# A change to a kernel

A Trainium2 kernel in raw Bass. Each change is traced through the code before it is run; then its result is given, and at the end why.

## The kernel

This version passes the check below.

~~~python
from contextlib import ExitStack
import numpy as np
import concourse.bass as bass
from concourse import mybir
P = 128
QUAD = 32
TILES_PER_PAIR = 2
CHUNK = 4
GROUP = 4
GROUPS_PER_UNIT = 16
def dlrm_tower(nc, table, dense, ids, W1, b1, W2, b2, W3, out):
    fp32, int32 = mybir.dt.float32, mybir.dt.int32
    ALU, ACT = mybir.AluOpType, mybir.ActivationFunctionType
    B, F = ids.shape
    D = dense.shape[1]
    N1, N2 = W2.shape
    V = F + 1
    KT = -(-F // 4)
    last_rows = (F - 4 * (KT - 1)) * QUAD
    PAIRS = B // (P * TILES_PER_PAIR)
    NS = P * TILES_PER_PAIR
    UNITS = P // (GROUP * GROUPS_PER_UNIT)
    CHUNKS = -(-V // CHUNK)
    C1, C2 = N1 // P, N2 // P
    first_pair_row = D + F
    last_dense_row = first_pair_row + F * (F - 1) // 2
    DMA = 16
    evacs = [(CHUNKS + 1) // 2, CHUNKS // 2]
    with ExitStack() as ctx:
        def sb(name, shape, dt=fp32):
            return ctx.enter_context(nc.sbuf_tensor(name, shape, dt))
        def sem(name):
            return ctx.enter_context(nc.semaphore(name))
        ids_sb = sb("ids_sb", [P, TILES_PER_PAIR, F], int32)
        rows = sb("rows", [P, TILES_PER_PAIR, V, D])
        vecs_t = sb("vecs_t", [D, TILES_PER_PAIR, P, QUAD])
        dense_t = sb("dense_t", [D, NS])
        dots = sb("dots", [P, KT, NS])
        h1 = sb("h1", [P, C1, NS])
        h2 = sb("h2", [P, C2, NS])
        y = sb("y", [1, B])
        w_dots = sb("w_dots", [P, KT, N1])
        w_dense = sb("w_dense", [D, 2, N1])
        w2 = sb("w2", [P, C1, N2])
        w3 = sb("w3", [P, C2])
        bias1 = sb("bias1", [P, C1])
        bias2 = sb("bias2", [P, C2])
        ident = sb("ident", [P, P])
        chunk_ps = [ctx.enter_context(nc.psum_tensor(f"chunk_ps{b}", [P, CHUNK, P], fp32)) for b in range(2)]
        gram_ps = ctx.enter_context(nc.psum_tensor("gram_ps", [P, GROUPS_PER_UNIT, P], fp32))
        mlp_ps = [ctx.enter_context(nc.psum_tensor(f"mlp_ps{b}", [P, 2, NS], fp32)) for b in range(2)]
        ids_landed = [sem(f"ids_landed{h}") for h in range(TILES_PER_PAIR)]
        dense_landed = [sem(f"dense_landed{h}") for h in range(TILES_PER_PAIR)]
        rows_landed = [sem(f"rows_landed{h}") for h in range(TILES_PER_PAIR)]
        gathers_begun = sem("gathers_begun")
        weights_landed = sem("weights_landed")
        w_dots_zeroed = sem("w_dots_zeroed")
        w_dense_landed = sem("w_dense_landed")
        w_dense_summed = sem("w_dense_summed")
        ident_zeroed = sem("ident_zeroed")
        ident_ready = sem("ident_ready")
        pads_zeroed = sem("pads_zeroed")
        transposed = [sem(f"transposed{b}") for b in range(2)]
        chunk_moved = [sem(f"chunk_moved{b}") for b in range(2)]
        gram_ready = sem("gram_ready")
        dots_moved = [sem(f"dots_moved{e}") for e in range(2)]
        layer1_ready = [sem(f"layer1_ready{b}") for b in range(2)]
        h1_ready = [sem(f"h1_ready{b}") for b in range(2)]
        layer2_ready = [sem(f"layer2_ready{b}") for b in range(2)]
        h2_ready = [sem(f"h2_ready{b}") for b in range(2)]
        y_ps_ready = sem("y_ps_ready")
        y_moved = sem("y_moved")
        out_written = sem("out_written")
        ids_of = ids.rearrange("(i h p) f -> i h p f", h=TILES_PER_PAIR, p=P)
        dense_of = dense.rearrange("(i h p) d -> i h p d", h=TILES_PER_PAIR, p=P)
        def slot_used(i, h):
            return (i * TILES_PER_PAIR + h - TILES_PER_PAIR + 1) * evacs[0]
        def move_chunk(engine_copy, b, c, h):
            n = min(CHUNK, V - CHUNK * c)
            if c == CHUNKS - 1:
                engine_copy(dense_t[:, h * P:(h + 1) * P], chunk_ps[b][:, n - 1, :])
            return engine_copy(vecs_t[:, h, :, CHUNK * c:CHUNK * c + n].rearrange("d s v -> d v s"),
                               chunk_ps[b][:, 0:n, :])
        def move_dots(engine_copy, blocks, h, u):
            at = h * P + u * GROUP * GROUPS_PER_UNIT
            for s in blocks:
                for q in range(4):
                    n = len(range(q, F, 4))
                    last = engine_copy(
                        dots[q * QUAD:(q + 1) * QUAD, 0:n, at + s:at + GROUP * GROUPS_PER_UNIT:GROUP]
                        .rearrange("f k g -> f g k"),
                        gram_ps[s * QUAD:(s + 1) * QUAD, :, s * F + q:(s + 1) * F:4])
            return last
        block = ctx.enter_context(nc.Block())
        @block.sync
        def _(sp):
            for h in range(TILES_PER_PAIR):
                sp.dma_start(ids_sb[:, h, :], ids_of[0, h]).then_inc(ids_landed[h], DMA)
                sp.dma_start(rows[:, h, F, :], dense_of[0, h]).then_inc(dense_landed[h], DMA)
            with sp.Fori(1, PAIRS) as i:
                for h in range(TILES_PER_PAIR):
                    sp.wait_ge(rows_landed[h], i * (F * DMA))
                    sp.dma_start(ids_sb[:, h, :], ids_of[bass.ds(i, 1), h].rearrange("o p f -> (o p) f")).then_inc(ids_landed[h], DMA)
                    sp.wait_ge(transposed[0], slot_used(i, h))
                    sp.dma_start(rows[:, h, F, :], dense_of[bass.ds(i, 1), h].rearrange("o p d -> (o p) d")).then_inc(dense_landed[h], DMA)
            sp.wait_ge(y_moved, PAIRS)
            sp.dma_start(out.rearrange("b o -> o b"), y[:], allow_slow_non_contiguous=True).then_inc(out_written, DMA)
            sp.wait_ge(out_written, DMA)
        @block.gpsimd
        def _(pool):
            nc.gpsimd.memset(ident[:], 0.0).then_inc(ident_zeroed, 1)
            pool.wait_ge(ident_zeroed, 1)
            nc.gpsimd.affine_select(out=ident[:], in_=ident[:], compare_op=ALU.not_equal, fill=1.0,
                                    base=0, pattern=[[-1, P]], channel_multiplier=1).then_inc(ident_ready, 1)
            def gather(h):
                for f in range(F):
                    nc.gpsimd.indirect_dma_start(
                        out=rows[:, h, f, :], out_offset=None, in_=table[f],
                        in_offset=bass.IndirectOffsetOnAxis(ap=ids_sb[:, h, f:f + 1], axis=0),
                    ).then_inc(rows_landed[h], DMA)
            for h in range(TILES_PER_PAIR):
                pool.wait_ge(ids_landed[h], DMA)
                gather(h)
            with pool.Fori(1, PAIRS) as i:
                for h in range(TILES_PER_PAIR):
                    pool.wait_ge(ids_landed[h], (i + 1) * DMA)
                    pool.wait_ge(transposed[0], slot_used(i, h))
                    pool.sem_inc(gathers_begun, 1)
                    gather(h)
        @block.scalar
        def _(act):
            def copy(out_ap, in_ap):
                return nc.scalar.activation(out_ap, in_ap, ACT.Copy)
            act.dma_start(w_dense[:, 0, :], W1[0:D, :]).then_inc(w_dense_landed, DMA)
            act.dma_start(w_dense[:, 1, :], W1[last_dense_row:last_dense_row + D, :]).then_inc(w_dense_landed, DMA)
            act.dma_start(w2[:], W2.rearrange("(c p) n -> p c n", p=P)).then_inc(weights_landed, DMA)
            act.dma_start(w3[:], W3.rearrange("(c p) o -> p (c o)", p=P), allow_slow_non_contiguous=True).then_inc(weights_landed, DMA)
            act.dma_start(bias1[:], b1.rearrange("(c p) -> p c", p=P), allow_slow_non_contiguous=True).then_inc(weights_landed, DMA)
            act.dma_start(bias2[:], b2.rearrange("(c p) -> p c", p=P), allow_slow_non_contiguous=True).then_inc(weights_landed, DMA)
            act.wait_ge(w_dots_zeroed, 1)
            row = first_pair_row
            for g in range(F - 1):
                at, n = (g % 4) * QUAD, F - 1 - g
                act.dma_start(w_dots[at + g + 1:at + F, g // 4, :], W1[row:row + n, :]).then_inc(weights_landed, DMA)
                row += n
            for q in range(4):
                at, n = q * QUAD + F, len(range(q, F, 4))
                act.dma_start(w_dots[at:at + 1, 0:n, :],
                              W1[D + q:D + F:4, :].rearrange("(o k) n -> o k n", o=1)).then_inc(weights_landed, DMA)
            with act.Fori(0, PAIRS) as i:
                for h in range(TILES_PER_PAIR):
                    for c in range(1, CHUNKS, 2):
                        act.wait_ge(transposed[1], (i * TILES_PER_PAIR + h) * evacs[1] + c // 2 + 1)
                        move_chunk(copy, 1, c, h).then_inc(chunk_moved[1], 1)
                    for u in range(UNITS):
                        act.wait_ge(gram_ready, (i * TILES_PER_PAIR + h) * UNITS + u + 1)
                        move_dots(copy, (2, 3), h, u).then_inc(dots_moved[1], 1)
                act.wait_ge(layer1_ready[1], i + 1)
                for c in range(2, 4):
                    last = nc.scalar.activation(h1[:, c, :], mlp_ps[1][:, c - 2, :], ACT.Relu, bias=bias1[:, c:c + 1])
                last.then_inc(h1_ready[1], 1)
                act.wait_ge(layer2_ready[1], i + 1)
                nc.scalar.activation(h2[:, 1, :], mlp_ps[1][:, 0, :], ACT.Relu, bias=bias2[:, 1:2]).then_inc(h2_ready[1], 1)
        @block.vector
        def _(dve):
            nc.vector.memset(w_dots[:], 0.0).then_inc(w_dots_zeroed, 1)
            nc.vector.memset(vecs_t[:, :, :, V:QUAD], 0.0).then_inc(pads_zeroed, 1)
            dve.wait_ge(w_dense_landed, 2 * DMA)
            nc.vector.tensor_tensor(w_dense[:, 0, :], w_dense[:, 0, :], w_dense[:, 1, :], ALU.add).then_inc(w_dense_summed, 1)
            dve.wait_ge(weights_landed, (4 + F - 1 + 4) * DMA)
            with dve.Fori(0, PAIRS) as i:
                for h in range(TILES_PER_PAIR):
                    for c in range(0, CHUNKS, 2):
                        dve.wait_ge(transposed[0], (i * TILES_PER_PAIR + h) * evacs[0] + c // 2 + 1)
                        move_chunk(nc.vector.tensor_copy, 0, c, h).then_inc(chunk_moved[0], 1)
                    for u in range(UNITS):
                        dve.wait_ge(gram_ready, (i * TILES_PER_PAIR + h) * UNITS + u + 1)
                        move_dots(nc.vector.tensor_copy, (0, 1), h, u).then_inc(dots_moved[0], 1)
                dve.wait_ge(layer1_ready[0], i + 1)
                for c in range(2):
                    last = nc.vector.tensor_scalar(h1[:, c, :], mlp_ps[0][:, c, :], bias1[:, c:c + 1], 0.0, ALU.add, ALU.max)
                last.then_inc(h1_ready[0], 1)
                dve.wait_ge(layer2_ready[0], i + 1)
                nc.vector.tensor_scalar(h2[:, 0, :], mlp_ps[0][:, 0, :], bias2[:, 0:1], 0.0, ALU.add, ALU.max).then_inc(h2_ready[0], 1)
                dve.wait_ge(y_ps_ready, i + 1)
                nc.vector.tensor_scalar(y[:, bass.ds(i * NS, NS)], mlp_ps[0][0:1, 1, :], 1.0, None, ALU.mult).then_inc(y_moved, 1)
        @block.tensor
        def _(pe):
            pe.wait_ge(ident_ready, 1)
            pe.wait_ge(pads_zeroed, 1)
            pe.wait_ge(w_dense_summed, 1)
            pe.wait_ge(weights_landed, (4 + F - 1 + 4) * DMA)
            with pe.Fori(0, PAIRS) as i:
                for h in range(TILES_PER_PAIR):
                    tile = i * TILES_PER_PAIR + h
                    pe.wait_ge(rows_landed[h], (i + 1) * (F * DMA))
                    pe.wait_ge(dense_landed[h], (i + 1) * DMA)
                    for c in range(CHUNKS):
                        b = c % 2
                        if c >= 2:
                            pe.wait_ge(chunk_moved[b], tile * evacs[b] + c // 2)
                        for v in range(CHUNK * c, min(V, CHUNK * (c + 1))):
                            last = nc.tensor.transpose(chunk_ps[b][:, v - CHUNK * c, :], rows[:, h, v, :], ident[:])
                        last.then_inc(transposed[b], 1)
                    for b in range(2):
                        pe.wait_ge(chunk_moved[b], tile * evacs[b] + evacs[b])
                    for u in range(UNITS):
                        if (h, u) != (0, 0):
                            for e in range(2):
                                pe.wait_ge(dots_moved[e], tile * UNITS + u)
                        for n in range(GROUPS_PER_UNIT):
                            at = (u * GROUPS_PER_UNIT + n) * GROUP
                            last = nc.tensor.matmul(
                                gram_ps[:, n, 0:GROUP * F].rearrange("p (s g) -> p s g", s=GROUP),
                                vecs_t[:, h, at:at + GROUP, :].rearrange("d s v -> d (s v)"),
                                vecs_t[:, h, at:at + GROUP, 0:F], start=True, stop=True)
                        last.then_inc(gram_ready, 1)
                for e in range(2):
                    pe.wait_ge(dots_moved[e], (i + 1) * (TILES_PER_PAIR * UNITS))
                for c in range(C1):
                    to, cols = mlp_ps[c // 2][:, c % 2, :], slice(c * P, (c + 1) * P)
                    nc.tensor.matmul(to, w_dense[:, 0, cols], dense_t[:], start=True, stop=False)
                    for k in range(KT):
                        n = last_rows if k == KT - 1 else P
                        last = nc.tensor.matmul(to, w_dots[0:n, k, cols], dots[0:n, k, :], start=False, stop=(k == KT - 1))
                    if c % 2:
                        last.then_inc(layer1_ready[c // 2], 1)
                for b in range(2):
                    pe.wait_ge(h1_ready[b], i + 1)
                for m in range(C2):
                    for c in range(C1):
                        last = nc.tensor.matmul(mlp_ps[m][:, 0, :], w2[:, c, m * P:(m + 1) * P], h1[:, c, :],
                                                start=(c == 0), stop=(c == C1 - 1))
                    last.then_inc(layer2_ready[m], 1)
                for b in range(2):
                    pe.wait_ge(h2_ready[b], i + 1)
                for m in range(C2):
                    last = nc.tensor.matmul(mlp_ps[0][0:1, 1, :], w3[:, m:m + 1], h2[:, m, :],
                                            start=(m == 0), stop=(m == C2 - 1))
                last.then_inc(y_ps_ready, 1)
def kernel(**inputs):
    import concourse.bacc as bacc
    from concourse.bass_utils import run_bass_kernel_spmd
    nc = bacc.Bacc("TRN2", target_bir_lowering=False, num_devices=1)
    arrays, aps = {}, {}
    for name, a in inputs.items():
        a = np.ascontiguousarray(a)
        arrays[f"in_{name}"] = a
        aps[name] = nc.dram_tensor(f"in_{name}", a.shape, mybir.dt.from_np(a.dtype), kind="ExternalInput").ap()
    B, F = inputs["ids"].shape
    out = nc.dram_tensor("out_y", (B, 1), mybir.dt.float32, kind="ExternalOutput").ap()
    dlrm_tower(nc, [aps[f"tbl_{f}"] for f in range(F)], aps["r_dense_features"], aps["ids"],
               aps["W_top1"], aps["b_top1"], aps["W_top2"], aps["b_top2"], aps["W_top3"], out)
    return run_bass_kernel_spmd(nc, [arrays], core_ids=[0]).results[0]["out_y"]
~~~

## The check

Each version is built for the chip and then run in the instruction-level simulator with its race detector on. The run must end, and the outputs must be finite and agree with the reference within bounds. A version can fail by a data race, a semaphore race, a deadlock, NaN or inf, wrong values, a read of memory that it has not written, or a refusal by the build. The simulator fills memory that was never written with NaN and refuses most reads of bytes that still belong to an earlier tile.

## Change 1, to the kernel above

~~~diff
--- before.py
+++ after.py
@@ -4,12 +4,23 @@
 from concourse import mybir
 P = 128
 QUAD = 32
-TILES_PER_PAIR = 2
+TILES = 2
 CHUNK = 4
 GROUP = 4
 GROUPS_PER_UNIT = 16
-def dlrm_tower(nc, table, dense, ids, W1, b1, W2, b2, W3, out):
-    fp32, int32 = mybir.dt.float32, mybir.dt.int32
+ROWS_AT_MOST = 1024
+ON_CHIP = (9, 14, 15, 16, 24, 25)
+DMA = 16
+def runs_of(vectors):
+    runs = []
+    for n, v in enumerate(vectors):
+        if runs and v == runs[-1][0] + runs[-1][1]:
+            runs[-1][1] += 1
+        else:
+            runs.append([v, 1, n])
+    return runs
+def dlrm_tower(nc, table, dense, ids, ids_t, W1, b1, W2, b2, W3, out):
+    fp32, fp32r, int32 = mybir.dt.float32, mybir.dt.float32r, mybir.dt.int32
     ALU, ACT = mybir.AluOpType, mybir.ActivationFunctionType
     B, F = ids.shape
     D = dense.shape[1]
@@ -17,23 +28,44 @@
     V = F + 1
     KT = -(-F // 4)
     last_rows = (F - 4 * (KT - 1)) * QUAD
-    PAIRS = B // (P * TILES_PER_PAIR)
-    NS = P * TILES_PER_PAIR
+    NS = P * TILES
+    PAIRS = B // NS
     UNITS = P // (GROUP * GROUPS_PER_UNIT)
-    CHUNKS = -(-V // CHUNK)
     C1, C2 = N1 // P, N2 // P
     first_pair_row = D + F
     last_dense_row = first_pair_row + F * (F - 1) // 2
-    DMA = 16
-    evacs = [(CHUNKS + 1) // 2, CHUNKS // 2]
+    WEIGHT_DMAS = 4 + (F - 1) + 4
+    gathered = [f for f in range(F) if f not in ON_CHIP]
+    sources = gathered + [F]
+    G, X = len(gathered), len(ON_CHIP)
+    TR = table[ON_CHIP[0]].shape[0]
+    M = ROWS_AT_MOST // P
+    TP = TR // M
+    assert all(table[f].shape[0] == TR for f in ON_CHIP) and TP * M == TR
+    chunks = [[0, 1, 2, 3], [4, 5, 6, 7], [10, 11, 12, 13], [17, 18, 19, 20], [21, 22, 23], [8, F]]
+    CHUNKS = len(chunks)
+    assert sorted(sum(chunks, [])) == sources and CHUNKS == X
+    fills = [(kind, n) for n in range(X) for kind in ("table", "tile 0")] + [("tile 1", n) for n in range(CHUNKS)]
+    PER_BANK = len(fills) // 2
+    assert len(fills) % 2 == 0
+    DOT_BLOCKS = {0: (0,), 1: (1, 2, 3)}
+    def fill_no(kind, n):
+        at = fills.index((kind, n))
+        return at % 2, at // 2
     with ExitStack() as ctx:
         def sb(name, shape, dt=fp32):
             return ctx.enter_context(nc.sbuf_tensor(name, shape, dt))
         def sem(name):
             return ctx.enter_context(nc.semaphore(name))
-        ids_sb = sb("ids_sb", [P, TILES_PER_PAIR, F], int32)
-        rows = sb("rows", [P, TILES_PER_PAIR, V, D])
-        vecs_t = sb("vecs_t", [D, TILES_PER_PAIR, P, QUAD])
+        ids_sb = sb("ids_sb", [P, TILES, F], int32)
+        ids_wide = sb("ids_wide", [TP, X, NS], int32)
+        row_id = sb("row_id", [TP, M], int32)
+        onehot = sb("onehot", [TP, 2, M, NS], fp32r)
+        table_hi = sb("table_hi", [TP, X, M, D], fp32r)
+        table_lo = sb("table_lo", [TP, X, M, D], fp32r)
+        rows = sb("rows", [P, TILES, len(sources), D])
+        vecs_hi = sb("vecs_hi", [D, NS, QUAD], fp32r)
+        vecs_lo = sb("vecs_lo", [D, NS, QUAD], fp32r)
         dense_t = sb("dense_t", [D, NS])
         dots = sb("dots", [P, KT, NS])
         h1 = sb("h1", [P, C1, NS])
@@ -46,22 +78,32 @@
         bias1 = sb("bias1", [P, C1])
         bias2 = sb("bias2", [P, C2])
         ident = sb("ident", [P, P])
-        chunk_ps = [ctx.enter_context(nc.psum_tensor(f"chunk_ps{b}", [P, CHUNK, P], fp32)) for b in range(2)]
+        staging = [dots[0:TP, 0:M * D // NS, :], h1[0:TP, 0:M * D // NS, :]]
+        fill_ps = [ctx.enter_context(nc.psum_tensor(f"fill_ps{b}", [P, CHUNK * P], fp32)) for b in range(2)]
         gram_ps = ctx.enter_context(nc.psum_tensor("gram_ps", [P, GROUPS_PER_UNIT, P], fp32))
         mlp_ps = [ctx.enter_context(nc.psum_tensor(f"mlp_ps{b}", [P, 2, NS], fp32)) for b in range(2)]
-        ids_landed = [sem(f"ids_landed{h}") for h in range(TILES_PER_PAIR)]
-        dense_landed = [sem(f"dense_landed{h}") for h in range(TILES_PER_PAIR)]
-        rows_landed = [sem(f"rows_landed{h}") for h in range(TILES_PER_PAIR)]
+        by_vector = [fill_ps[b][:].rearrange("d (v s) -> d v s", s=P) for b in range(2)]
+        by_part = [fill_ps[b][:].rearrange("d (a s) -> d a s", s=NS) for b in range(2)]
+        ids_landed = [sem(f"ids_landed{h}") for h in range(TILES)]
+        dense_landed = [sem(f"dense_landed{h}") for h in range(TILES)]
+        rows_landed = [sem(f"rows_landed{h}") for h in range(TILES)]
         gathers_begun = sem("gathers_begun")
+        ids_wide_landed = sem("ids_wide_landed")
+        table_landed = [sem(f"table_landed{s}") for s in range(2)]
+        table_hi_ready = sem("table_hi_ready")
+        table_lo_ready = sem("table_lo_ready")
         weights_landed = sem("weights_landed")
         w_dots_zeroed = sem("w_dots_zeroed")
         w_dense_landed = sem("w_dense_landed")
         w_dense_summed = sem("w_dense_summed")
         ident_zeroed = sem("ident_zeroed")
         ident_ready = sem("ident_ready")
+        row_id_ready = sem("row_id_ready")
         pads_zeroed = sem("pads_zeroed")
-        transposed = [sem(f"transposed{b}") for b in range(2)]
-        chunk_moved = [sem(f"chunk_moved{b}") for b in range(2)]
+        onehot_ready = sem("onehot_ready")
+        filled = [sem(f"filled{b}") for b in range(2)]
+        hi_moved = [sem(f"hi_moved{b}") for b in range(2)]
+        lo_moved = [sem(f"lo_moved{b}") for b in range(2)]
         gram_ready = sem("gram_ready")
         dots_moved = [sem(f"dots_moved{e}") for e in range(2)]
         layer1_ready = [sem(f"layer1_ready{b}") for b in range(2)]
@@ -71,22 +113,23 @@
         y_ps_ready = sem("y_ps_ready")
         y_moved = sem("y_moved")
         out_written = sem("out_written")
-        ids_of = ids.rearrange("(i h p) f -> i h p f", h=TILES_PER_PAIR, p=P)
-        dense_of = dense.rearrange("(i h p) d -> i h p d", h=TILES_PER_PAIR, p=P)
-        def slot_used(i, h):
-            return (i * TILES_PER_PAIR + h - TILES_PER_PAIR + 1) * evacs[0]
-        def move_chunk(engine_copy, b, c, h):
-            n = min(CHUNK, V - CHUNK * c)
-            if c == CHUNKS - 1:
-                engine_copy(dense_t[:, h * P:(h + 1) * P], chunk_ps[b][:, n - 1, :])
-            return engine_copy(vecs_t[:, h, :, CHUNK * c:CHUNK * c + n].rearrange("d s v -> d v s"),
-                               chunk_ps[b][:, 0:n, :])
-        def move_dots(engine_copy, blocks, h, u):
+        ids_of = ids.rearrange("(i h p) f -> i h p f", h=TILES, p=P)
+        dense_of = dense.rearrange("(i h p) d -> i h p d", h=TILES, p=P)
+        def moves_of(kind, n):
+            b, _ = fill_no(kind, n)
+            if kind == "table":
+                f = ON_CHIP[n]
+                return [(None, lambda vecs: vecs[:, :, f])]
+            h = int(kind[-1])
+            return [(by_vector[b][:, at:at + m, :],
+                     lambda vecs, f=f, m=m: vecs[:, h * P:(h + 1) * P, f:f + m].rearrange("d s v -> d v s"))
+                    for f, m, at in runs_of(chunks[n])]
+        def move_dots(copy, blocks, h, u):
             at = h * P + u * GROUP * GROUPS_PER_UNIT
             for s in blocks:
                 for q in range(4):
                     n = len(range(q, F, 4))
-                    last = engine_copy(
+                    last = copy(
                         dots[q * QUAD:(q + 1) * QUAD, 0:n, at + s:at + GROUP * GROUPS_PER_UNIT:GROUP]
                         .rearrange("f k g -> f g k"),
                         gram_ps[s * QUAD:(s + 1) * QUAD, :, s * F + q:(s + 1) * F:4])
@@ -94,15 +137,41 @@
         block = ctx.enter_context(nc.Block())
         @block.sync
         def _(sp):
-            for h in range(TILES_PER_PAIR):
+            for h in range(TILES):
                 sp.dma_start(ids_sb[:, h, :], ids_of[0, h]).then_inc(ids_landed[h], DMA)
-                sp.dma_start(rows[:, h, F, :], dense_of[0, h]).then_inc(dense_landed[h], DMA)
+            sp.dma_start(ids_wide[:], ids_t[:, 0:NS].partition_broadcast(TP)).then_inc(ids_wide_landed, DMA)
+            for h in range(TILES):
+                sp.dma_start(rows[:, h, G, :], dense_of[0, h]).then_inc(dense_landed[h], DMA)
+            for x, f in enumerate(ON_CHIP):
+                if x >= 2:
+                    sp.wait_ge(table_lo_ready, x - 1)
+                sp.dma_start(staging[x % 2].rearrange("p a b -> p (a b)"),
+                             table[f].rearrange("(p m) d -> p (m d)", m=M)).then_inc(table_landed[x % 2], DMA)
+            sp.dma_start(w_dense[:, 0, :], W1[0:D, :]).then_inc(w_dense_landed, DMA)
+            sp.dma_start(w_dense[:, 1, :], W1[last_dense_row:last_dense_row + D, :]).then_inc(w_dense_landed, DMA)
+            sp.dma_start(w2[:], W2.rearrange("(c p) n -> p c n", p=P)).then_inc(weights_landed, DMA)
+            sp.dma_start(w3[:], W3.rearrange("(c p) o -> p (c o)", p=P), allow_slow_non_contiguous=True).then_inc(weights_landed, DMA)
+            sp.dma_start(bias1[:], b1.rearrange("(c p) -> p c", p=P), allow_slow_non_contiguous=True).then_inc(weights_landed, DMA)
+            sp.dma_start(bias2[:], b2.rearrange("(c p) -> p c", p=P), allow_slow_non_contiguous=True).then_inc(weights_landed, DMA)
+            sp.wait_ge(w_dots_zeroed, 1)
+            row = first_pair_row
+            for g in range(F - 1):
+                at, n = (g % 4) * QUAD, F - 1 - g
+                sp.dma_start(w_dots[at + g + 1:at + F, g // 4, :], W1[row:row + n, :]).then_inc(weights_landed, DMA)
+                row += n
+            for q in range(4):
+                at, n = q * QUAD + F, len(range(q, F, 4))
+                sp.dma_start(w_dots[at:at + 1, 0:n, :],
+                             W1[D + q:D + F:4, :].rearrange("(o k) n -> o k n", o=1)).then_inc(weights_landed, DMA)
             with sp.Fori(1, PAIRS) as i:
-                for h in range(TILES_PER_PAIR):
-                    sp.wait_ge(rows_landed[h], i * (F * DMA))
+                sp.wait_ge(onehot_ready, i * X)
+                sp.dma_start(ids_wide[:], ids_t[:, bass.ds(i * NS, NS)].partition_broadcast(TP)).then_inc(ids_wide_landed, DMA)
+                for h in range(TILES):
+                    sp.wait_ge(rows_landed[h], i * (G * DMA))
                     sp.dma_start(ids_sb[:, h, :], ids_of[bass.ds(i, 1), h].rearrange("o p f -> (o p) f")).then_inc(ids_landed[h], DMA)
-                    sp.wait_ge(transposed[0], slot_used(i, h))
-                    sp.dma_start(rows[:, h, F, :], dense_of[bass.ds(i, 1), h].rearrange("o p d -> (o p) d")).then_inc(dense_landed[h], DMA)
+                    b, no = fill_no(f"tile {h}", CHUNKS - 1)
+                    sp.wait_ge(filled[b], (i - 1) * PER_BANK + (no + 1))
+                    sp.dma_start(rows[:, h, G, :], dense_of[bass.ds(i, 1), h].rearrange("o p d -> (o p) d")).then_inc(dense_landed[h], DMA)
             sp.wait_ge(y_moved, PAIRS)
             sp.dma_start(out.rearrange("b o -> o b"), y[:], allow_slow_non_contiguous=True).then_inc(out_written, DMA)
             sp.wait_ge(out_written, DMA)
@@ -112,136 +181,238 @@
             pool.wait_ge(ident_zeroed, 1)
             nc.gpsimd.affine_select(out=ident[:], in_=ident[:], compare_op=ALU.not_equal, fill=1.0,
                                     base=0, pattern=[[-1, P]], channel_multiplier=1).then_inc(ident_ready, 1)
+            nc.gpsimd.iota(row_id[:], pattern=[[1, M]], base=0, channel_multiplier=M).then_inc(row_id_ready, 1)
             def gather(h):
-                for f in range(F):
+                for n, f in enumerate(gathered):
                     nc.gpsimd.indirect_dma_start(
-                        out=rows[:, h, f, :], out_offset=None, in_=table[f],
+                        out=rows[:, h, n, :], out_offset=None, in_=table[f],
                         in_offset=bass.IndirectOffsetOnAxis(ap=ids_sb[:, h, f:f + 1], axis=0),
                     ).then_inc(rows_landed[h], DMA)
-            for h in range(TILES_PER_PAIR):
+            for h in range(TILES):
                 pool.wait_ge(ids_landed[h], DMA)
                 gather(h)
             with pool.Fori(1, PAIRS) as i:
-                for h in range(TILES_PER_PAIR):
+                for h in range(TILES):
                     pool.wait_ge(ids_landed[h], (i + 1) * DMA)
-                    pool.wait_ge(transposed[0], slot_used(i, h))
+                    b, no = fill_no(f"tile {h}", CHUNKS - 1)
+                    pool.wait_ge(filled[b], (i - 1) * PER_BANK + (no + 1))
                     pool.sem_inc(gathers_begun, 1)
                     gather(h)
         @block.scalar
         def _(act):
             def copy(out_ap, in_ap):
                 return nc.scalar.activation(out_ap, in_ap, ACT.Copy)
-            act.dma_start(w_dense[:, 0, :], W1[0:D, :]).then_inc(w_dense_landed, DMA)
-            act.dma_start(w_dense[:, 1, :], W1[last_dense_row:last_dense_row + D, :]).then_inc(w_dense_landed, DMA)
-            act.dma_start(w2[:], W2.rearrange("(c p) n -> p c n", p=P)).then_inc(weights_landed, DMA)
-            act.dma_start(w3[:], W3.rearrange("(c p) o -> p (c o)", p=P), allow_slow_non_contiguous=True).then_inc(weights_landed, DMA)
-            act.dma_start(bias1[:], b1.rearrange("(c p) -> p c", p=P), allow_slow_non_contiguous=True).then_inc(weights_landed, DMA)
-            act.dma_start(bias2[:], b2.rearrange("(c p) -> p c", p=P), allow_slow_non_contiguous=True).then_inc(weights_landed, DMA)
-            act.wait_ge(w_dots_zeroed, 1)
-            row = first_pair_row
-            for g in range(F - 1):
-                at, n = (g % 4) * QUAD, F - 1 - g
-                act.dma_start(w_dots[at + g + 1:at + F, g // 4, :], W1[row:row + n, :]).then_inc(weights_landed, DMA)
-                row += n
-            for q in range(4):
-                at, n = q * QUAD + F, len(range(q, F, 4))
-                act.dma_start(w_dots[at:at + 1, 0:n, :],
-                              W1[D + q:D + F:4, :].rearrange("(o k) n -> o k n", o=1)).then_inc(weights_landed, DMA)
-            with act.Fori(0, PAIRS) as i:
-                for h in range(TILES_PER_PAIR):
-                    for c in range(1, CHUNKS, 2):
-                        act.wait_ge(transposed[1], (i * TILES_PER_PAIR + h) * evacs[1] + c // 2 + 1)
-                        move_chunk(copy, 1, c, h).then_inc(chunk_moved[1], 1)
-                    for u in range(UNITS):
-                        act.wait_ge(gram_ready, (i * TILES_PER_PAIR + h) * UNITS + u + 1)
-                        move_dots(copy, (2, 3), h, u).then_inc(dots_moved[1], 1)
-                act.wait_ge(layer1_ready[1], i + 1)
-                for c in range(2, 4):
-                    last = nc.scalar.activation(h1[:, c, :], mlp_ps[1][:, c - 2, :], ACT.Relu, bias=bias1[:, c:c + 1])
-                last.then_inc(h1_ready[1], 1)
-                act.wait_ge(layer2_ready[1], i + 1)
-                nc.scalar.activation(h2[:, 1, :], mlp_ps[1][:, 0, :], ACT.Relu, bias=bias2[:, 1:2]).then_inc(h2_ready[1], 1)
+            for x in range(X):
+                act.wait_ge(table_landed[x % 2], (x // 2 + 1) * DMA)
+                copy(table_hi[:, x].rearrange("p m d -> p (m d)"),
+                     staging[x % 2].rearrange("p a b -> p (a b)")).then_inc(table_hi_ready, 1)
+            act.wait_ge(weights_landed, WEIGHT_DMAS * DMA)
+            def move_hi(i, kind, n):
+                b, no = fill_no(kind, n)
+                act.wait_ge(filled[b], i * PER_BANK + (no + 1))
+                for part, slots in moves_of(kind, n):
+                    last = copy(slots(vecs_hi), by_part[b][:, 0, :] if part is None else part)
+                if kind != "table" and n == CHUNKS - 1:
+                    h = int(kind[-1])
+                    last = copy(dense_t[:, h * P:(h + 1) * P], by_vector[b][:, len(chunks[n]) - 1, :])
+                last.then_inc(hi_moved[b], 1)
+            def relu1(i, b):
+                act.wait_ge(layer1_ready[b], i + 1)
+                for c in (2 * b, 2 * b + 1):
+                    last = nc.scalar.activation(h1[:, c, :], mlp_ps[b][:, c % 2, :], ACT.Relu, bias=bias1[:, c:c + 1])
+                last.then_inc(h1_ready[b], 1)
+            def relu2(i, m):
+                act.wait_ge(layer2_ready[m], i + 1)
+                nc.scalar.activation(h2[:, m, :], mlp_ps[m][:, 0, :], ACT.Relu, bias=bias2[:, m:m + 1]).then_inc(h2_ready[m], 1)
+            def unit(i, h, u):
+                act.wait_ge(gram_ready, (i * TILES + h) * UNITS + (u + 1))
+                move_dots(copy, DOT_BLOCKS[1], h, u).then_inc(dots_moved[1], 1)
+            def pair(i, before):
+                for n in range(X):
+                    if before is not None and n == 0:
+                        relu1(before, 0)
+                    move_hi(i, "table", n)
+                    move_hi(i, "tile 0", n)
+                    if before is not None and n == 1:
+                        relu1(before, 1)
+                unit(i, 0, 0)
+                if before is not None:
+                    relu2(before, 0)
+                unit(i, 0, 1)
+                if before is not None:
+                    relu2(before, 1)
+                for n in range(CHUNKS):
+                    move_hi(i, "tile 1", n)
+                unit(i, 1, 0)
+                unit(i, 1, 1)
+            pair(0, None)
+            with act.Fori(1, PAIRS) as i:
+                pair(i, i - 1)
+            for b in range(2):
+                relu1(PAIRS - 1, b)
+            for m in range(C2):
+                relu2(PAIRS - 1, m)
         @block.vector
         def _(dve):
             nc.vector.memset(w_dots[:], 0.0).then_inc(w_dots_zeroed, 1)
-            nc.vector.memset(vecs_t[:, :, :, V:QUAD], 0.0).then_inc(pads_zeroed, 1)
+            for vecs in (vecs_hi, vecs_lo):
+                nc.vector.memset(vecs[:, :, V:QUAD].bitcast(fp32), 0.0).then_inc(pads_zeroed, 1)
+            def build_onehot(i, x):
+                nc.vector.tensor_tensor(
+                    onehot[:, x % 2], ids_wide[:, x, :].unsqueeze(1).to_broadcast([TP, M, NS]),
+                    row_id[:].unsqueeze(2).to_broadcast([TP, M, NS]), ALU.is_equal).then_inc(onehot_ready, 1)
+            def move_lo(i, kind, n):
+                b, no = fill_no(kind, n)
+                dve.wait_ge(hi_moved[b], i * PER_BANK + (no + 1))
+                for part, slots in moves_of(kind, n):
+                    if part is None:
+                        last = nc.vector.tensor_copy(slots(vecs_lo), by_part[b][:, 1, :])
+                    else:
+                        last = nc.vector.tensor_tensor(slots(vecs_lo), part, slots(vecs_hi).bitcast(fp32), ALU.subtract)
+                last.then_inc(lo_moved[b], 1)
+            def unit(i, h, u):
+                dve.wait_ge(gram_ready, (i * TILES + h) * UNITS + (u + 1))
+                move_dots(nc.vector.tensor_copy, DOT_BLOCKS[0], h, u).then_inc(dots_moved[0], 1)
+            def move_y(i):
+                dve.wait_ge(y_ps_ready, i + 1)
+                at = y[:, i * NS:(i + 1) * NS] if isinstance(i, int) else y[:, bass.ds(i * NS, NS)]
+                nc.vector.tensor_scalar(at, mlp_ps[0][0:1, 1, :], 1.0, None, ALU.mult).then_inc(y_moved, 1)
+            def pair(i, before):
+                dve.wait_ge(ids_wide_landed, (i + 1) * DMA)
+                for x in range(2):
+                    build_onehot(i, x)
+                for n in range(X):
+                    move_lo(i, "table", n)
+                    if n + 2 < X:
+                        build_onehot(i, n + 2)
+                    move_lo(i, "tile 0", n)
+                unit(i, 0, 0)
+                unit(i, 0, 1)
+                for n in range(CHUNKS):
+                    move_lo(i, "tile 1", n)
+                unit(i, 1, 0)
+                unit(i, 1, 1)
+                if before is not None:
+                    move_y(before)
+            for x in range(X):
+                dve.wait_ge(table_hi_ready, x + 1)
+                nc.vector.tensor_tensor(table_lo[:, x].rearrange("p m d -> p (m d)"),
+                                        staging[x % 2].rearrange("p a b -> p (a b)"),
+                                        table_hi[:, x].rearrange("p m d -> p (m d)").bitcast(fp32),
+                                        ALU.subtract).then_inc(table_lo_ready, 1)
             dve.wait_ge(w_dense_landed, 2 * DMA)
             nc.vector.tensor_tensor(w_dense[:, 0, :], w_dense[:, 0, :], w_dense[:, 1, :], ALU.add).then_inc(w_dense_summed, 1)
-            dve.wait_ge(weights_landed, (4 + F - 1 + 4) * DMA)
-            with dve.Fori(0, PAIRS) as i:
-                for h in range(TILES_PER_PAIR):
-                    for c in range(0, CHUNKS, 2):
-                        dve.wait_ge(transposed[0], (i * TILES_PER_PAIR + h) * evacs[0] + c // 2 + 1)
-                        move_chunk(nc.vector.tensor_copy, 0, c, h).then_inc(chunk_moved[0], 1)
-                    for u in range(UNITS):
-                        dve.wait_ge(gram_ready, (i * TILES_PER_PAIR + h) * UNITS + u + 1)
-                        move_dots(nc.vector.tensor_copy, (0, 1), h, u).then_inc(dots_moved[0], 1)
-                dve.wait_ge(layer1_ready[0], i + 1)
-                for c in range(2):
-                    last = nc.vector.tensor_scalar(h1[:, c, :], mlp_ps[0][:, c, :], bias1[:, c:c + 1], 0.0, ALU.add, ALU.max)
-                last.then_inc(h1_ready[0], 1)
-                dve.wait_ge(layer2_ready[0], i + 1)
-                nc.vector.tensor_scalar(h2[:, 0, :], mlp_ps[0][:, 0, :], bias2[:, 0:1], 0.0, ALU.add, ALU.max).then_inc(h2_ready[0], 1)
-                dve.wait_ge(y_ps_ready, i + 1)
-                nc.vector.tensor_scalar(y[:, bass.ds(i * NS, NS)], mlp_ps[0][0:1, 1, :], 1.0, None, ALU.mult).then_inc(y_moved, 1)
+            dve.wait_ge(row_id_ready, 1)
+            pair(0, None)
+            with dve.Fori(1, PAIRS) as i:
+                pair(i, i - 1)
+            move_y(PAIRS - 1)
         @block.tensor
         def _(pe):
-            pe.wait_ge(ident_ready, 1)
-            pe.wait_ge(pads_zeroed, 1)
-            pe.wait_ge(w_dense_summed, 1)
-            pe.wait_ge(weights_landed, (4 + F - 1 + 4) * DMA)
-            with pe.Fori(0, PAIRS) as i:
-                for h in range(TILES_PER_PAIR):
-                    tile = i * TILES_PER_PAIR + h
-                    pe.wait_ge(rows_landed[h], (i + 1) * (F * DMA))
+            def wait_bank(i, b, no):
+                if not (isinstance(i, int) and i == 0 and no == 0):
+                    pe.wait_ge(lo_moved[b], i * PER_BANK + no)
+            def look_up(i, x):
+                b, no = fill_no("table", x)
+                if isinstance(i, int):
+                    pe.wait_ge(table_lo_ready, x + 1)
+                pe.wait_ge(onehot_ready, i * X + (x + 1))
+                wait_bank(i, b, no)
+                for a, part in enumerate((table_hi, table_lo)):
+                    for m in range(M):
+                        last = nc.tensor.matmul(by_part[b][:, a, :], part[:, x, m, :], onehot[:, x % 2, m, :],
+                                                start=(m == 0), stop=(m == M - 1))
+                last.then_inc(filled[b], 1)
+            def transpose(i, h, n):
+                b, no = fill_no(f"tile {h}", n)
+                if n == 0:
+                    pe.wait_ge(rows_landed[h], (i + 1) * (G * DMA))
                     pe.wait_ge(dense_landed[h], (i + 1) * DMA)
-                    for c in range(CHUNKS):
-                        b = c % 2
-                        if c >= 2:
-                            pe.wait_ge(chunk_moved[b], tile * evacs[b] + c // 2)
-                        for v in range(CHUNK * c, min(V, CHUNK * (c + 1))):
-                            last = nc.tensor.transpose(chunk_ps[b][:, v - CHUNK * c, :], rows[:, h, v, :], ident[:])
-                        last.then_inc(transposed[b], 1)
-                    for b in range(2):
-                        pe.wait_ge(chunk_moved[b], tile * evacs[b] + evacs[b])
-                    for u in range(UNITS):
-                        if (h, u) != (0, 0):
-                            for e in range(2):
-                                pe.wait_ge(dots_moved[e], tile * UNITS + u)
-                        for n in range(GROUPS_PER_UNIT):
-                            at = (u * GROUPS_PER_UNIT + n) * GROUP
-                            last = nc.tensor.matmul(
-                                gram_ps[:, n, 0:GROUP * F].rearrange("p (s g) -> p s g", s=GROUP),
-                                vecs_t[:, h, at:at + GROUP, :].rearrange("d s v -> d (s v)"),
-                                vecs_t[:, h, at:at + GROUP, 0:F], start=True, stop=True)
-                        last.then_inc(gram_ready, 1)
-                for e in range(2):
-                    pe.wait_ge(dots_moved[e], (i + 1) * (TILES_PER_PAIR * UNITS))
-                for c in range(C1):
-                    to, cols = mlp_ps[c // 2][:, c % 2, :], slice(c * P, (c + 1) * P)
+                wait_bank(i, b, no)
+                for at, v in enumerate(chunks[n]):
+                    last = nc.tensor.transpose(by_vector[b][:, at, :], rows[:, h, sources.index(v), :], ident[:])
+                last.then_inc(filled[b], 1)
+            def wait_vecs(i, h):
+                for n in (CHUNKS - 2, CHUNKS - 1):
+                    b, no = fill_no(f"tile {h}", n)
+                    pe.wait_ge(lo_moved[b], i * PER_BANK + (no + 1))
+            def gram(i, h, u):
+                if not (h == 0 and u == 0):
+                    for e in range(2):
+                        pe.wait_ge(dots_moved[e], (i * TILES + h) * UNITS + u)
+                for n in range(GROUPS_PER_UNIT):
+                    at = h * P + (u * GROUPS_PER_UNIT + n) * GROUP
+                    to = gram_ps[:, n, 0:GROUP * F]
+                    for turn, (a, b) in enumerate(((vecs_hi, vecs_hi), (vecs_hi, vecs_lo), (vecs_lo, vecs_hi))):
+                        last = nc.tensor.matmul(to.rearrange("p (s g) -> p s g", s=GROUP),
+                                                a[:, at:at + GROUP, :].rearrange("d s v -> d (s v)"),
+                                                b[:, at:at + GROUP, 0:F], start=(turn == 0), stop=(turn == 2))
+                last.then_inc(gram_ready, 1)
+            def layer1(i, b):
+                if b == 0:
+                    for e in range(2):
+                        pe.wait_ge(dots_moved[e], (i + 1) * (TILES * UNITS))
+                for c in (2 * b, 2 * b + 1):
+                    to, cols = mlp_ps[b][:, c % 2, :], slice(c * P, (c + 1) * P)
                     nc.tensor.matmul(to, w_dense[:, 0, cols], dense_t[:], start=True, stop=False)
                     for k in range(KT):
                         n = last_rows if k == KT - 1 else P
                         last = nc.tensor.matmul(to, w_dots[0:n, k, cols], dots[0:n, k, :], start=False, stop=(k == KT - 1))
-                    if c % 2:
-                        last.then_inc(layer1_ready[c // 2], 1)
-                for b in range(2):
-                    pe.wait_ge(h1_ready[b], i + 1)
+                last.then_inc(layer1_ready[b], 1)
+            def layer2(i, m):
+                if m == 0:
+                    for b in range(2):
+                        pe.wait_ge(h1_ready[b], i + 1)
+                for c in range(C1):
+                    last = nc.tensor.matmul(mlp_ps[m][:, 0, :], w2[:, c, m * P:(m + 1) * P], h1[:, c, :],
+                                            start=(c == 0), stop=(c == C1 - 1))
+                last.then_inc(layer2_ready[m], 1)
+            def layer3(i):
                 for m in range(C2):
-                    for c in range(C1):
-                        last = nc.tensor.matmul(mlp_ps[m][:, 0, :], w2[:, c, m * P:(m + 1) * P], h1[:, c, :],
-                                                start=(c == 0), stop=(c == C1 - 1))
-                    last.then_inc(layer2_ready[m], 1)
-                for b in range(2):
-                    pe.wait_ge(h2_ready[b], i + 1)
+                    pe.wait_ge(h2_ready[m], i + 1)
                 for m in range(C2):
                     last = nc.tensor.matmul(mlp_ps[0][0:1, 1, :], w3[:, m:m + 1], h2[:, m, :],
                                             start=(m == 0), stop=(m == C2 - 1))
                 last.then_inc(y_ps_ready, 1)
+            def pair(i, before):
+                for n in range(X):
+                    if before is not None and n == 0:
+                        layer1(before, 0)
+                    look_up(i, n)
+                    transpose(i, 0, n)
+                    if before is not None and n == 1:
+                        layer1(before, 1)
+                wait_vecs(i, 0)
+                gram(i, 0, 0)
+                if before is not None:
+                    layer2(before, 0)
+                gram(i, 0, 1)
+                if before is not None:
+                    layer2(before, 1)
+                for n in range(CHUNKS):
+                    transpose(i, 1, n)
+                wait_vecs(i, 1)
+                gram(i, 1, 0)
+                if before is not None:
+                    layer3(before)
+                gram(i, 1, 1)
+            pe.wait_ge(ident_ready, 1)
+            pe.wait_ge(pads_zeroed, 2)
+            pair(0, None)
+            pe.wait_ge(w_dense_summed, 1)
+            pe.wait_ge(weights_landed, WEIGHT_DMAS * DMA)
+            with pe.Fori(1, PAIRS) as i:
+                pair(i, i - 1)
+            for b in range(2):
+                layer1(PAIRS - 1, b)
+            for m in range(C2):
+                layer2(PAIRS - 1, m)
+            layer3(PAIRS - 1)
 def kernel(**inputs):
     import concourse.bacc as bacc
     from concourse.bass_utils import run_bass_kernel_spmd
     nc = bacc.Bacc("TRN2", target_bir_lowering=False, num_devices=1)
+    inputs["ids_t"] = np.asarray(inputs["ids"]).T[list(ON_CHIP)]
     arrays, aps = {}, {}
     for name, a in inputs.items():
         a = np.ascontiguousarray(a)
@@ -249,6 +420,6 @@
         aps[name] = nc.dram_tensor(f"in_{name}", a.shape, mybir.dt.from_np(a.dtype), kind="ExternalInput").ap()
     B, F = inputs["ids"].shape
     out = nc.dram_tensor("out_y", (B, 1), mybir.dt.float32, kind="ExternalOutput").ap()
-    dlrm_tower(nc, [aps[f"tbl_{f}"] for f in range(F)], aps["r_dense_features"], aps["ids"],
+    dlrm_tower(nc, [aps[f"tbl_{f}"] for f in range(F)], aps["r_dense_features"], aps["ids"], aps["ids_t"],
                aps["W_top1"], aps["b_top1"], aps["W_top2"], aps["b_top2"], aps["W_top3"], out)
     return run_bass_kernel_spmd(nc, [arrays], core_ids=[0]).results[0]["out_y"]
~~~

### Trace

1. Hunks in order.
   - Constants and `runs_of`.
   - New argument `ids_t`, plus fill lists `fills`, `PER_BANK`, `DOT_BLOCKS`.
   - New SBUF: `ids_wide`, `row_id`, `onehot`, `table_hi/lo`, `vecs_hi/lo`. `rows` now holds 21 sources.
   - `staging` aliases `dots` and `h1`; `fill_ps` replaces `chunk_ps`.
   - Semaphores `filled`, `hi_moved`, `lo_moved`, `table_*`, `onehot_ready`, `ids_wide_landed`, `row_id_ready`.
   - SP takes the weight DMAs and table loads. Pool adds `iota` and gathers 20 tables.
   - ACT moves hi parts and does all ReLUs. DVE builds one-hots, moves lo parts and moves `y`.
   - PE is software-pipelined: the MLP of pair i-1 runs inside pair i.
   - The host transposes the ids.

2. Numbers. The assert on `chunks` forces F=26, so V=27, KT=7, G=20, X=6. The code implies D=128, C1=4 (ACT writes h1 columns 2 and 3), C2=2. `fills` has 18 entries, so PER_BANK=9. Table n goes to bank 0 as no n; tile 0 n goes to bank 1 as no n; tile 1 n goes to bank n%2 as no 6+n//2.

3. Space.
   - Bytes per partition: ids_sb 208, ids_wide 6144, row_id 32, onehot 16384, table_hi and table_lo 49152, rows 21504, vecs 65536.
   - Then dense_t 1024, dots 7168, h1 4096, h2 2048, w_dots 14336, w_dense 4096, w2 4096, small ones 544. Sum 196368, plus 4B for `y`.
   - The usable space is about 208 KiB, so B up to 4096 (212752, about 212832 with 32-byte padding) fits. B is not printed. No refusal is shown here.
   - PSUM: 2 + 4 + 2 banks = 8.

4. Staging reuse: can a DMA overwrite a table still being read? Load x=2 waits `table_lo_ready >= 1`. That increment follows DVE's subtract of x=0, which itself waited for ACT's hi copy. The alias with `dots` and `h1` closes too: PE's look-ups in pair 0 wait `table_lo_ready` up to 6 before any gram, so `move_dots` writes later. `table_landed[0]` has only one DMA in flight at a time.

5. One-hot: `row_id` is p*8+m and the table is loaded as `(p m)`, so they match. Slot n%2 is rebuilt for n+2 after `move_lo(i, "table", n)`, which waits `hi_moved`, hence `filled`, hence PE's reads. `ids_wide` is reloaded at `onehot_ready >= i*X`, after all six builds. `row_id_ready` is waited before pair 0. Values are sound: hi·hi+hi·lo+lo·hi keeps nearly fp32 accuracy.

6. Uninitialised slots in `vecs`: 27..31 are zeroed and PE waits `pads_zeroed` 2. The six on-chip slots come from table fills, the rest from runs such as 8 and 26 in the last chunk. Both hi and lo are complete. The memset goes through `.bitcast(fp32)`; the Trainium skill does not say whether the builder checks fp32r producers.

7. Fill banks: PE waits `lo_moved[b] >= 9i+no`, DVE's lo waits `hi_moved`, and ACT waits `filled`. For i=1, no=0 the wait is 9, the last move of pair 0. In `wait_vecs(i, 0)` only bank 1 is named (no 4 and 5), yet DVE moves table 5 before tile 0's n=5, and the VectorE queue is strict FIFO. ACT's matching hi copies precede these.

8. Gram: three matmuls per group, start on turn 0. Groups sharing a bank finish before the next start clears the bits. DVE reads quadrant 0 and ACT quadrants 1 to 3; the Trainium skill's PSUM page lets different quadrants of one bank be accessed together. PE waits both `dots_moved` before the next unit.

9. `dots` and `dense_t` with pipelining: layer1(i-1) is issued before gram(i,0,0) and before transpose(i,0,5), and matmuls complete in program order. So ACT's and DVE's writes for pair i come after. `h1` and `h2` likewise: relu1 waits `layer1_ready`, later on PE than the previous layer2.

10. `rows` reload: gather for h waits `filled` of tile h's chunk 5, after all its transposes. Closed by `pool.wait_ge(filled[b], (i - 1) * PER_BANK + (no + 1))`.

11. `mlp_ps[0]`: who reads it last? DVE's `move_y(before)` reads `mlp_ps[0][0:1, 1, :]`. In DVE's `pair` the tail is `unit(i, 1, 0)`, `unit(i, 1, 1)`, then `move_y(before)`. The next PE writer is `layer1(before, 0)` at the head of the following pair, writing `mlp_ps[0][:, 0, :]` and `[:, 1, :]`. Does it wait for the y read?

12. Run it. In pair 1, PE issues layer3(0) between gram(1,1,0) and gram(1,1,1). DVE's unit(1,1,1) raises `dots_moved[0]` to 8, and only then does DVE execute move_y(0). PE next does layer1(1,0), either at the head of pair 2 or in the tail if PAIRS=2. Its only waits are `dots_moved[e] >= (1+1)*(2*2) = 8`. That is met by unit(1,1,1), before move_y(0) has started. `y_moved` is waited only by SP. In the old kernel DVE moved y before the next pair's `dots_moved`, so the count of the next pair covered it; here the count no longer does.

13. Another path could close it: PE waits on `lo_moved` or `onehot_ready` for pair 2, which DVE raises after move_y(0). But in PE's `pair` the `if before is not None and n == 0: layer1(before, 0)` precedes `look_up(i, 0)`. ACT's `dots_moved[1]` has no dependence on move_y either. So nothing orders the pair; PE's write and DVE's read share bank and quadrant 0, the same bytes in column block 1. For a middle trip i, layer1(i-1,0) against move_y(i-2) is identical, and the loop and tail both repeat it.

14. The rest of the MLP: layer2(·,0) waits both `h1_ready`; layer3 waits both `h2_ready`, so ACT's reads of `mlp_ps` are ordered. The end `move_y(PAIRS - 1)` precedes SP's output by `y_moved`. No wait cycle appears: ACT's relu1(i-1) sits before its pair-i fills, and PE issues layer1(i-1,0) before them.

15. Weighing: the y read against the next layer 1 in `mlp_ps[0]` is unordered on every schedule, with PE and DVE released by the same increment. Wrong y values could follow, but the race is met first. A build refusal over fp32r is possible but unsupported. The forecast is a data race in PSUM.

Verdict before the run: it fails with a data race (chance of passing: 6 in 100).

### Result

The version failed with a data race.

~~~text
PsumBankConflict: PSUM bank conflict (core 0): PE WRITE(mlp_ps0) and the earlier DVE READ(mlp_ps0) both use PSUM bank 6, partitions 0-31, and nothing orders them: the earlier instruction is DVE instruction #95 and engine PE is only synchronized with DVE instructions through #94.
Prior Instruction I-896 : DVE TensorScalarPtr out=[dt.float32@y_set:R[DVE_tmp_894][[2048, 1], [1, 256]]] in=[dt.float32@mlp_ps0_set+256:[[512, 1], [1, 256]], 1] op0=AluOpType.mult reverse0=False op1=AluOpType.bypass reverse1=False apply_transpose=False is_tensor_scalar_addr=False is_scalar_tensor_tensor=False is_tensor_tensor_scan=False negate_second_output=False  update:S[y_moved]++1
Current Instruction I-1288 :  PE Matmult wait:S[dots_moved1]>=R[PE_tmp_1284] out=[dt.float32@mlp_ps0_set:[[512, 128], [1, 256]]] in=[dt.float32@dense_t_set:[[256, 128], [1, 256]], dt.float32@w_dense_set:[[1024, 128], [1, 128]]] start_tensor_calc=True stop_tensor_calc=False tile_size=(128, 128) tile_position=(0, 0) 
~~~

## Trying a fix

Steps 11 to 13 found this fault. The DVE read at mlp_ps0_set+256 is move_y; the PE Matmult is layer1's first, into columns 0-255 of the same bank 6, partitions 0-31. DVE #94 is synchronized, but move_y is #95, after the counted unit(i, 1, 1).

~~~diff
--- before.py
+++ after.py
@@ -292,7 +292,7 @@
                     move_lo(i, "tile 1", n)
                 unit(i, 1, 0)
+                if before is not None:
+                    move_y(before)
                 unit(i, 1, 1)
-                if before is not None:
-                    move_y(before)
             for x in range(X):
                 dve.wait_ge(table_hi_ready, x + 1)
~~~

With move_y(before) ahead of unit(i, 1, 1), the existing wait for dots_moved[0] >= 4(i+1) covers the y read. No count or space changes. PE issues layer3(before) before gram(i, 1, 1), and ACT supplies h2_ready without needing that last DVE unit, so no wait cycle forms. The final move_y stays paired with SP's wait. The main risk is a later race or a value error that the first stop hid. Chance of passing: 85 in 100.

The patched version passed the check.

The run confirms that the swap cures the fault in this check; the patched version was not run on a chip. Nothing else in the program changes. DVE's `unit(i, 1, 1)` now follows `move_y(before)`. It came after layer 3 before the swap too, since it waits for `gram(i, 1, 1)`, which PE issues after `layer3(before)`. Another place to mend would be `layer1`, with a wait on `y_moved` before its first write. The tries' names and counts agree with the code.

## Why change 1 failed

The rule is that two engines using one PSUM bank and quadrant need an order, even where their bytes differ. It comes from the message and the Trainium skill's PSUM page. Before the change, DVE moved y ahead of the next pair's units, so the `dots_moved` count that PE awaited covered the read. On a chip an overlap raises `PSUM_COLLISION` and spoils the read; whether timing makes it overlap was not run.

The trace in hindsight. Steps 11 to 13 decided it, and their counts hold.

Step 2: "The assert on `chunks` forces F=26" is false by itself. That assert also admits 24 and 25; indexing `table[25]` rules those out.

Step 14: "relu1(i-1) sits before its pair-i fills" holds only for b=0. `relu1(before, 1)` follows four pair-i fills, table and tile 0 for n=0 and 1, as `layer1(before, 1)` does on PE, so still no cycle.

Step 15: "released by the same increment" is false. `move_y` waits for `y_ps_ready`; the `dots_moved` increment releases only PE.

The doubts over SBUF space and fp32r are settled for this check: the patched version built and passed. The message's `y` row of 2048 gives B = 2048, so the SBUF total is 196368 + 8192 = 204560 bytes.

To carry over. When a change moves an access to a PSUM bank within an engine's stream, check that another engine's next access to that bank and quadrant still waits, directly or through other engines' waits, for a count that is raised by the moved access or by a compute instruction or a drain after it in that stream. A count raised by an earlier instruction does not cover it.
